# A change to a kernel

A Trainium2 kernel in raw Bass. Each change is traced through the code before it is run; then its result is given, and at the end why.

## The inputs

From the reference program:

~~~python
kernel_name = 'mk_prb_d2_jaxref_r4_50a30c'
~~~

The reference program's inputs, by name, type and shape:

~~~text
L0_attn_x: float32 [1, 4096, 256]
L0_attn_w_qkv: float32 [768, 256]
L0_attn_w_out: float32 [256, 256]
L0_attn_b_out: float32 [256]
L0_attn_proj: float32 [8, 32, 128]
L0_ffn_weight: float32 [256, 256]
L0_ffn_bias: float32 [256]
L1_attn_Wq: float32 [256, 256]
L1_attn_bq: float32 [256]
L1_attn_Wk: float32 [256, 256]
L1_attn_bk: float32 [256]
L1_attn_Wv: float32 [256, 256]
L1_attn_bv: float32 [256]
L1_attn_Wo: float32 [256, 256]
L1_attn_bo: float32 [256]
L1_attn_W1: float32 [256, 1024]
L1_attn_b1: float32 [1024]
L1_attn_W2: float32 [1024, 256]
L1_attn_b2: float32 [256]
L1_attn_g1: float32 [256]
L1_attn_beta1: float32 [256]
L1_attn_g2: float32 [256]
L1_attn_beta2: float32 [256]
L1_ffn_Wfc_s: float32 [256, 1024]
L1_ffn_bfc_s: float32 [1024]
L1_ffn_Wproj_s: float32 [1024, 256]
L1_ffn_bproj_s: float32 [256]
L1_ffn_Wr: float32 [256, 8]
L1_ffn_Wfc: float32 [8, 256, 1024]
L1_ffn_bfc: float32 [8, 1024]
L1_ffn_Wproj: float32 [8, 1024, 256]
L1_ffn_bproj: float32 [8, 256]
~~~

## The kernel

This version passes the check below. Parts that the changes do not touch are left out, as marked.

~~~python
from contextlib import ExitStack
import concourse.bass as bass
from concourse import mybir
f32 = mybir.dt.float32
bf16 = mybir.dt.bfloat16
u32 = mybir.dt.uint32
ALU = mybir.AluOpType
ACT = mybir.ActivationFunctionType
AX = mybir.AxisListType
P = 128
N_TOK = 4096
D = 256
DC = D // P
BLK = 512
NB = N_TOK // BLK
TPB = BLK // P
EPS = 1e-5
H0, HD0, F0 = 8, 32, 128
WIN = 32
QB = 32
FP6_MAX = 7.5
H1, HD1 = 16, 16
HG = 4
NG = H1 // HG
PARTS = 3
Q_PART = (0, 0, 1, 1, 0, 2)
K_PART = (0, 1, 0, 1, 2, 0)
ROWS = HD1 * len(Q_PART)
STACK = ROWS + PARTS
KT = N_TOK // P
KB = N_TOK // BLK
HID = 1024
HC = HID // P
NE = 8
def semaphores(nc, ctx, phase, names):
    return {n: ctx.enter_context(nc.semaphore(f"{phase}_{n}")) for n in names.split()}
class Chain:
    def __init__(self, eng, sem):
        self.eng, self.sem, self.base, self.n = eng, sem, 0, 0
    def step(self, ins):
        self.n += 1
        ins.then_inc(self.sem, 1)
        self.eng.wait_ge(self.sem, self.base + self.n)
    def mark(self, ins):
        self.n += 1
        ins.then_inc(self.sem, 1)
def wait_alone(eng, sem, value, spare):
    eng.wait_ge(sem, value)
    eng.sem_inc(spare, 1)
def start_at_one(eng, *sems):
    for s in sems:
        eng.sem_inc(s, 1)
def bcast(ap, n):
    return ap.unsqueeze(len(ap.shape)).to_broadcast(list(ap.shape) + [n])
A_USES = 28
D_USES = 28
BANKS = 4
FRONT_CHAIN = 58
def front(nc, io, scr):
    with ExitStack() as ctx:
        def sb(name, shape, dt=f32):
            return ctx.enter_context(nc.sbuf_tensor("f_" + name, shape, dt))
        S = semaphores(nc, ctx, "f", "w_load x_load x2_load tab_load consts ident_ok "
# ... lines 64 to 87 left out
        X = sb("X", [P, TPB, D])
        X2 = sb("X2", [P, TPB, D])
        XN = sb("XN", [P, TPB, D])
        XD = sb("XD", [P, TPB, D])
# ... lines 92 to 97 left out
        E = sb("E", [P, 2, BLK])
        R = sb("R", [P, 2, BLK])
        QP = sb("QP", [P, H0, 2, BLK])
        SW = sb("SW", [P, H0, TPB, P])
# ... lines 102 to 104 left out
        RES = sb("RES", [P, TPB, D])
        Z = sb("Z", [P, TPB, D])
# ... lines 107 to 109 left out
        rs = sb("rs", [P, 2, BLK])
        parts = sb("parts", [P, PARTS, 4, BLK], bf16)
        va = sb("va", [P, TPB, H1, 2 * HD1])
        st = sb("st", [P, TPB, 6])
# ... lines 114 to 121 left out
        ps = ctx.enter_context(nc.psum_tensor("f_ps", [P, 2 * BANKS, BLK], f32))
        def abank(u):
            return ps[:, u % BANKS, :]
        def dbank(u):
            return ps[:, BANKS + u % BANKS, :]
        A_XNT, A_XDT, A_QK, A_FEAT, A_XN1T, A_ZT = 0, 2, 4, 8, 24, 26
        D_V, D_WIN, D_ATT, D_OUT, D_GATE, D_QK, D_VA = 0, 2, 10, 14, 16, 18, 26
        block = ctx.enter_context(nc.Block())
        LOADS_W = 16
        @block.sync
        def _(sp):
# ... lines 133 to 156 left out
            def rows(t, i):
                return t[bass.ds(i * BLK, BLK), :].rearrange("(t p) c -> p t c", p=P)
            with sp.Fori(0, NB) as i:
                sp.wait_ge(S["xn_ready"], i * TPB + 1)
# ... lines 161 to 163 left out
                wait_alone(sp, S["d_drained"], i * D_USES + BANKS - 2, S["spare"])
                sp.dma_start(tab[:], io["rope"][:, :, bass.ds(i * BLK, BLK)]).then_inc(S["tab_load"], 16)
                sp.wait_ge(S["resid_ready"], (i + 1) * TPB + 1)
                sp.dma_start(rows(scr["resid"], i), RES[:]).then_inc(S["store_r"], 16)
                sp.dma_start(rows(scr["xn1"], i), XN1[:]).then_inc(S["store_r"], 16)
                sp.wait_ge(S["a_drained"], i * A_USES + DC + BANKS + A_XN1T + DC)
                sp.dma_start(scr["xn1T"][:, bass.ds(i * BLK, BLK)].rearrange("(c p) n -> p c n", p=P),
                             xn1T[:]).then_inc(S["store_t"], 16)
                sp.wait_ge(S["gates_ready"], i + 1)
                sp.dma_start(scr["gates"][bass.ds(i * BLK, BLK), :].rearrange("(t p) c -> p t c", p=P),
                             gates[:]).then_inc(S["store_g"], 16)
                sp.wait_ge(S["d_drained"], i * D_USES + BANKS + D_USES)
                sp.dma_start(scr["va"][bass.ds(i * BLK, BLK), :].rearrange("(t p) c -> p t c", p=P),
                             va[:].rearrange("p t h e -> p t (h e)")).then_inc(S["store_v"], 16)
                wait_alone(sp, S["lo_ready"], (i + 1) * 4 + 1, S["spare"])
                for n, name in enumerate(("qparts", "kparts")):
                    for r in range(PARTS):
                        sp.dma_start(
                            scr[name][r, :, bass.ds(i * BLK, BLK)].rearrange("(c p) n -> p c n", p=P),
                            parts[:, r, DC * n:DC * n + DC, :]).then_inc(S["store_p"], 16)
            sp.wait_ge(S["store_r"], NB * 32 + 1)
# ... lines 185 to 189 left out
        def _(pool):
            c = Chain(pool, S["pchain"])
            nc.gpsimd.memset(projp[:], 0.0).then_inc(S["consts"], 1)
            c.step(nc.gpsimd.memset(ident[:], 0.0))
            c.step(nc.gpsimd.affine_select(out=ident[:], in_=ident[:], compare_op=ALU.not_equal, fill=1.0,
                                           base=0, pattern=[[-1, P]], channel_multiplier=1))
            c.step(nc.gpsimd.memset(winmask[:], 1.0))
            wv3 = winmask[:].rearrange("p (w e) -> p w e", e=WIN)
            c.step(nc.gpsimd.affine_select(out=wv3, in_=wv3, compare_op=ALU.is_ge, fill=0.0,
                                           base=0, pattern=[[-WIN, P // WIN], [0, WIN]], channel_multiplier=1))
            c.step(nc.gpsimd.affine_select(out=wv3, in_=wv3, compare_op=ALU.is_ge, fill=0.0,
                                           base=WIN - 1, pattern=[[WIN, P // WIN], [0, WIN]], channel_multiplier=-1))
            nc.gpsimd.memset(ones32[:], 1.0)
            nc.gpsimd.memset(mhalf[:], -0.5)
            c.step(nc.gpsimd.memset(va[:], 0.0))
            c.step(nc.gpsimd.memset(va[:, :, :, HD1:HD1 + 1], 1.0))
            nc.gpsimd.memset(g1s[0][:], 0.0).then_inc(S["ident_ok"], 1)
            with pool.Fori(0, NB) as i:
                c.base, c.n = 7 + i * 2, 0
                for k in range(3):
                    pool.wait_ge(S["rstd_in"], i * 3 + k + 1)
                    nc.gpsimd.tensor_tensor(rstd[:], ve[:], mhalf[:], ALU.pow).then_inc(S["rstd_out"], 1)
                for m in range(4):
                    pool.wait_ge(S["d_drained"], i * D_USES + BANKS + D_QK + 2 * m + 2)
                    nc.gpsimd.tensor_tensor(rc[:, m, :], rc[:, m, :], rs[:, m % 2, :], ALU.add).then_inc(S["rot_ready"], 1)
                for m in range(4):
                    pool.wait_ge(S["hi_ready"], i * 4 + m + 1)
                    nc.gpsimd.tensor_tensor(rc[:, m, :], rc[:, m, :], parts[:, 0, m, :], ALU.subtract).then_inc(S["r1_ready"], 1)
                for m in range(4):
                    pool.wait_ge(S["mid_ready"], i * 4 + m + 1)
                    nc.gpsimd.tensor_tensor(parts[:, 2, m, :], rc[:, m, :], parts[:, 1, m, :], ALU.subtract).then_inc(S["lo_ready"], 1)
        @block.scalar
        def _(act):
            act.sem_inc(S["a_drained"], BANKS)
            act.sem_inc(S["feat"], 2)
            act.wait_ge(S["a_filled"], DC)
            for k in range(DC):
                nc.scalar.copy(wdT[:, k, :], abank(k)[:, 0:D]).then_inc(S["a_drained"], 1)
            with act.Fori(0, NB) as i:
                fil = i * A_USES + DC
                for k in range(DC):
                    act.wait_ge(S["a_filled"], fil + A_XNT + k + 1)
                    ins = nc.scalar.copy(xnT[:, k, :], abank(DC + A_XNT + k))
                    ins.then_inc(S["a_drained"], 1)
                for k in range(DC):
                    act.wait_ge(S["a_filled"], fil + A_XDT + k + 1)
                    nc.scalar.copy(xdT[:, k, :], abank(DC + A_XDT + k)).then_inc(S["a_drained"], 1)
                for k in range(2 * DC):
                    act.wait_ge(S["a_filled"], fil + A_QK + k + 1)
                    nc.scalar.copy(qkT[:, k, :], abank(DC + A_QK + k)).then_inc(S["a_drained"], 1)
                for u in range(2 * H0):
                    act.wait_ge(S["a_filled"], fil + A_FEAT + u + 1)
                    act.wait_ge(S["feat"], i * 2 * H0 + u + 1)
                    nc.scalar.activation(E[:, u % 2, :], abank(DC + A_FEAT + u), ACT.Exp)
                    nc.scalar.activation(R[:, u % 2, :], abank(DC + A_FEAT + u), ACT.Relu).then_inc(S["a_drained"], 1)
                for k in range(DC):
                    act.wait_ge(S["a_filled"], fil + A_XN1T + k + 1)
                    act.wait_ge(S["store_t"], i * 16 + 1)
                    nc.scalar.copy(xn1T[:, k, :], abank(DC + A_XN1T + k)).then_inc(S["a_drained"], 1)
                act.wait_ge(S["d_drained"], i * D_USES + BANKS + D_GATE + 2)
                nc.scalar.activation(gt[1][:], gt[0][:], ACT.Exp).then_inc(S["gate_e_out"], 1)
                for k in range(DC):
                    act.wait_ge(S["a_filled"], fil + A_ZT + k + 1)
                    nc.scalar.activation(zT[:, k, :], abank(DC + A_ZT + k), ACT.Identity,
                                         bias=be1c[:, k:k + 1], scale=g1c[:, k:k + 1]).then_inc(S["a_drained"], 1)
                act.wait_ge(S["store_p"], i * 96 + 1)
                for m in range(4):
                    act.wait_ge(S["rot_ready"], i * 4 + m + 1)
                    nc.scalar.copy(parts[:, 0, m, :], rc[:, m, :]).then_inc(S["hi_ready"], 1)
                for m in range(4):
                    act.wait_ge(S["r1_ready"], i * 4 + m + 1)
                    nc.scalar.copy(parts[:, 1, m, :], rc[:, m, :]).then_inc(S["mid_ready"], 1)
        @block.vector
        def _(dve):
            c = Chain(dve, S["chain"])
            V = nc.vector
            dve.sem_inc(S["d_drained"], BANKS)
            def fp6(src, dst, t1, t2, n):
                g = n // QB
                s3 = src.rearrange("p (g e) -> p g e", e=QB)
                t13 = t1.rearrange("p (g e) -> p g e", e=QB)
                c.step(V.tensor_reduce(sc[:, 0:g], s3, AX.X, ALU.max, apply_absolute_value=True))
                c.step(V.tensor_scalar(sc[:, 0:g], sc[:, 0:g], 1.0 / FP6_MAX, 1e-30, ALU.mult, ALU.max))
                c.step(V.reciprocal(isc[:, 0:g], sc[:, 0:g]))
                c.step(V.tensor_tensor(t13, s3, bcast(isc[:, 0:g], QB), ALU.mult))
                c.step(V.tensor_scalar(t2.bitcast(u32), t1.bitcast(u32), 0x7F800000, None, ALU.bitwise_and))
                c.step(V.tensor_scalar(t2, t2, 1.0, None, ALU.max))
                c.step(V.scalar_tensor_tensor(t1, t2, -1.5 * 2.0 ** -24, t1, ALU.mult, ALU.add))
                c.step(V.scalar_tensor_tensor(t1, t2, 1.5 * 2.0 ** 20, t1, ALU.mult, ALU.add))
# ... lines 279 to 300 left out
            with dve.Fori(0, NB) as i:
# ... lines 302 to 313 left out
                for u in range(2 * H0):
                    dve.wait_ge(S["a_drained"], i * A_USES + BANKS + DC + A_FEAT + u + 1)
                    ins = V.scalar_tensor_tensor(QP[:, u // 2, u % 2, :], E[:, u % 2, :], 1.0, R[:, u % 2, :],
                                                 ALU.min, ALU.add)
                    ins.then_inc(S["feat"], 1)
                for h in range(H0):
# ... lines 320 to 348 left out
                lg = dbank(D_GATE)[:, 0:TPB * NE].rearrange("p (t e) -> p t e", e=NE)
                c.step(V.tensor_reduce(g1s[0][:], lg, AX.X, ALU.max))
                V.tensor_tensor(gt[0][:], lg, bcast(g1s[0][:], NE), ALU.subtract).then_inc(S["d_drained"], 2)
                dve.wait_ge(S["gate_e_out"], i + 1)
                c.step(V.tensor_reduce(g1s[0][:], gt[1][:], AX.X, ALU.add))
                c.step(V.reciprocal(g1s[0][:], g1s[0][:]))
                c.step(V.tensor_tensor(gt[1][:], gt[1][:], bcast(g1s[0][:], NE), ALU.mult))
                for k, (src, one) in enumerate(((gt[1], gt[2]), (gt[3], gt[4]))):
                    c.step(V.tensor_reduce(g1s[1][:], src[:], AX.X, ALU.max))
                    c.step(V.tensor_tensor(one[:], src[:], bcast(g1s[1][:], NE), ALU.is_equal))
                    c.step(V.tensor_tensor(one[:], one[:], idxkey[:], ALU.mult))
                    c.step(V.tensor_reduce(g1s[2][:], one[:], AX.X, ALU.max))
                    c.step(V.tensor_tensor(one[:], one[:], bcast(g1s[2][:], NE), ALU.is_equal))
                    if k == 0:
                        c.step(V.scalar_tensor_tensor(gt[3][:], one[:], -2.0, src[:], ALU.mult, ALU.add))
                c.step(V.tensor_tensor(gt[2][:], gt[2][:], gt[4][:], ALU.add))
                c.step(V.tensor_tensor(gt[2][:], gt[2][:], gt[1][:], ALU.mult))
                c.step(V.tensor_reduce(g1s[1][:], gt[2][:], AX.X, ALU.add))
                c.step(V.reciprocal(g1s[1][:], g1s[1][:]))
                dve.wait_ge(S["store_g"], i * 16 + 1)
                V.tensor_tensor(gates[:], gt[2][:], bcast(g1s[1][:], NE), ALU.mult).then_inc(S["gates_ready"], 1)
                dve.wait_ge(S["tab_load"], 16 * i + 16)
                for m in range(4):
                    for s in range(2):
                        u = D_QK + 2 * m + s
                        dve.wait_ge(S["d_filled"], dfil + u + 1)
                        if s and m >= 2:
                            dve.wait_ge(S["rot_ready"], i * 4 + m - 1)
                        if m == 0 and s == 0:
                            dve.wait_ge(S["lo_ready"], i * 4 + 1)
                        dst = rs[:, m % 2, :] if s else rc[:, m, :]
                        V.scalar_tensor_tensor(dst, dbank(u), bqk[:, 2 * m + s:2 * m + s + 1], tab[:, s, :],
                                               ALU.add, ALU.mult).then_inc(S["d_drained"], 1)
# ... lines 382 to 390 left out
        def _(pe):
            T = nc.tensor
# ... lines 393 to 399 left out
            with pe.Fori(0, NB) as i:
                abase, dbase = i * A_USES + DC, i * D_USES
                def transposes(src, use, k):
                    pe.wait_ge(S["a_drained"], abase + use + k + 1)
                    for t in range(TPB):
                        last = T.transpose(abank(DC + use + k)[:, t * P:(t + 1) * P], src[:, t, k * P:(k + 1) * P], ident[:])
                    last.then_inc(S["a_filled"], 1)
                pe.wait_ge(S["xn_ready"], (i + 1) * TPB + 1)
                for k in range(DC):
                    transposes(XN, A_XNT, k)
                pe.wait_ge(S["xd_ready"], i + 1)
                for k in range(DC):
                    transposes(XD, A_XDT, k)
                for m in range(2 * DC):
                    pe.wait_ge(S["a_drained"], abase + A_QK + m + 1)
                    if m == 0:
                        pe.wait_ge(S["a_drained"], abase + BANKS + A_XNT + DC)
                    for k in range(DC):
                        last = T.matmul(abank(DC + A_QK + m), wqkv[:, k, m * P:(m + 1) * P], xnT[:, k, :],
                                        start=k == 0, stop=k == DC - 1)
                    last.then_inc(S["a_filled"], 1)
                for t in range(TPB):
                    if t % 2 == 0:
                        pe.wait_ge(S["d_drained"], dbase + D_V + t // 2 + 1)
                    for k in range(DC):
                        last = T.matmul(dbank(D_V + t // 2)[:, t % 2 * D:(t % 2 + 1) * D], xnT[:, k, t * P:(t + 1) * P],
                                        wqkv[:, k, 2 * D:3 * D], start=k == 0, stop=k == DC - 1)
                    if t % 2:
                        last.then_inc(S["d_filled"], 1)
                for u in range(2 * H0):
                    h, s = u // 2, u % 2
                    pe.wait_ge(S["a_drained"], abase + A_FEAT + u + 1)
                    if u == 0:
                        pe.wait_ge(S["a_drained"], abase + BANKS + A_QK + 2 * DC)
                    T.matmul(abank(DC + A_FEAT + u), projp[:, h, :], qkT[:, DC * s + h // 4, :],
                             start=True, stop=True).then_inc(S["a_filled"], 1)
                for h in range(H0):
                    pe.wait_ge(S["d_drained"], dbase + D_WIN + h + 1)
                    pe.wait_ge(S["feat"], i * 2 * H0 + 2 + 2 * h + 2)
                    for t in range(TPB):
                        last = T.matmul(dbank(D_WIN + h)[:, t * P:(t + 1) * P], QP[:, h, 1, t * P:(t + 1) * P],
                                        QP[:, h, 0, t * P:(t + 1) * P], start=True, stop=True)
                    last.then_inc(S["d_filled"], 1)
                pe.wait_ge(S["d_drained"], dbase + BANKS + D_WIN + H0)
                for k in range(DC):
                    pe.wait_ge(S["d_drained"], dbase + D_ATT + 2 * k + 2)
                    for s in range(2):
                        for t in range(TPB):
                            for j in range(4):
                                h = 4 * k + j
                                lhs = ones32[:] if s else v0[:, t, h * HD0:(h + 1) * HD0]
                                last = T.matmul(dbank(D_ATT + 2 * k + s)[j * HD0:(j + 1) * HD0, t * P:(t + 1) * P],
                                                lhs, SW[:, h, t, :], start=True, stop=True)
                        last.then_inc(S["d_filled"], 1)
                for t in range(TPB):
                    if t % 2 == 0:
                        pe.wait_ge(S["d_drained"], dbase + D_OUT + t // 2 + 1)
                    if t == 0:
                        pe.wait_ge(S["d_drained"], dbase + BANKS + D_ATT + 4)
                    for k in range(DC):
                        T.matmul(dbank(D_OUT + t // 2)[:, t % 2 * D:(t % 2 + 1) * D], attT[:, k, t * P:(t + 1) * P],
                                 wout[:, k, :], start=k == 0, stop=False)
                    for k in range(DC):
                        last = T.matmul(dbank(D_OUT + t // 2)[:, t % 2 * D:(t % 2 + 1) * D], xdT[:, k, t * P:(t + 1) * P],
                                        wdT[:, k, :], start=False, stop=k == DC - 1)
                    if t % 2:
                        last.then_inc(S["d_filled"], 1)
                pe.wait_ge(S["xn1_ready"], (i + 1) * TPB)
                for k in range(DC):
                    transposes(XN1, A_XN1T, k)
                pe.wait_ge(S["d_drained"], dbase + D_GATE + 2)
                pe.wait_ge(S["a_drained"], abase + BANKS + A_XN1T + DC)
                for t in range(TPB):
                    for k in range(DC):
                        last = T.matmul(dbank(D_GATE)[:, t * NE:(t + 1) * NE], xn1T[:, k, t * P:(t + 1) * P], wr[:, k, :],
                                        start=k == 0, stop=k == DC - 1)
                last.then_inc(S["d_filled"], 2)
                pe.wait_ge(S["z_ready"], (i + 1) * TPB)
                for k in range(DC):
                    transposes(Z, A_ZT, k)
                for m in range(4):
                    for s in range(2):
                        u = D_QK + 2 * m + s
                        pe.wait_ge(S["d_drained"], dbase + u + 1)
                        if u == D_QK:
                            pe.wait_ge(S["a_drained"], abase + BANKS + A_ZT + DC)
                        w0 = (m // 2) * 2 * D + s * D + (m % 2) * P
                        for k in range(DC):
                            last = T.matmul(dbank(u), wqk[:, k, w0:w0 + P], zT[:, k, :], start=k == 0, stop=k == DC - 1)
                        last.then_inc(S["d_filled"], 1)
                for t in range(TPB):
                    if t % 2 == 0:
                        pe.wait_ge(S["d_drained"], dbase + D_VA + t // 2 + 1)
                    for k in range(DC):
                        last = T.matmul(dbank(D_VA + t // 2)[:, t % 2 * D:(t % 2 + 1) * D], zT[:, k, t * P:(t + 1) * P],
                                        wv[:, k, :], start=k == 0, stop=k == DC - 1)
                    if t % 2:
                        last.then_inc(S["d_filled"], 1)
def layouts(a):
    import numpy as np
    c = np.ascontiguousarray
    swap = np.arange(D).reshape(-1, 2)[:, ::-1].reshape(-1)
    col = lambda v: c(v.reshape(-1, P).T)
    bq, bk = a["L1_attn_bq"], a["L1_attn_bk"]
    b8 = np.stack([x for b in (bq, bk) for m in range(DC) for x in (b[m * P:(m + 1) * P], b[swap][m * P:(m + 1) * P])], 1)
    freq = (1.0 / np.float32(10000.0) ** (np.arange(0, HD1, 2, dtype=np.float32) / np.float32(HD1))).astype(np.float32)
    ang = np.arange(N_TOK, dtype=np.float32)[None, :] * freq[:, None]
    pair = np.arange(P) % HD1 // 2
    sign = np.where(np.arange(P) % 2 == 0, -1.0, 1.0).astype(np.float32)
    rope = np.stack([np.cos(ang)[pair], np.sin(ang)[pair] * sign[:, None]], 1).astype(np.float32)
    return {
        "x": c(a["L0_attn_x"].reshape(N_TOK, D)),
        "wqkvT": c(a["L0_attn_w_qkv"].T), "woutT": c(a["L0_attn_w_out"].T),
        "proj": a["L0_attn_proj"], "b_out": a["L0_attn_b_out"],
        "ffn_w": a["L0_ffn_weight"], "ffn_bias": a["L0_ffn_bias"],
        "Wq": a["L1_attn_Wq"], "Wq_swap": c(a["L1_attn_Wq"][:, swap]),
        "Wk": a["L1_attn_Wk"], "Wk_swap": c(a["L1_attn_Wk"][:, swap]),
        "Wv": a["L1_attn_Wv"], "bv": a["L1_attn_bv"], "bqk": c(b8),
        "g1c": col(a["L1_attn_g1"]), "be1c": col(a["L1_attn_beta1"]),
        "Wr": a["L1_ffn_Wr"],
        "rope": c(rope), "idxkey": np.tile(np.arange(NE, 0, -1, dtype=np.float32), TPB),
        "Wo": a["L1_attn_Wo"], "bo": a["L1_attn_bo"],
        "W1": a["L1_attn_W1"], "b1c": col(a["L1_attn_b1"]), "W2": a["L1_attn_W2"], "b2": a["L1_attn_b2"],
        "g2c": col(a["L1_attn_g2"]), "be2c": col(a["L1_attn_beta2"]),
        "Wfc_s": a["L1_ffn_Wfc_s"], "bfc_s": col(a["L1_ffn_bfc_s"]),
        "Wproj_s": a["L1_ffn_Wproj_s"], "bproj_s": a["L1_ffn_bproj_s"],
        "Wfc": a["L1_ffn_Wfc"], "bfc": c(a["L1_ffn_bfc"].reshape(NE, HC, P).transpose(2, 0, 1)),
        "Wproj": a["L1_ffn_Wproj"], "bproj": a["L1_ffn_bproj"],
    }
def scratch(nc):
    def dram(name, shape, dt=f32):
        return nc.dram_tensor("scr_" + name, shape, dt).ap()
    return {
        "resid": dram("resid", (N_TOK, D)), "xn1": dram("xn1", (N_TOK, D)), "xn1T": dram("xn1T", (D, N_TOK)),
        "gates": dram("gates", (N_TOK, NE)), "va": dram("va", (N_TOK, H1 * 2 * HD1)),
        "qparts": dram("qparts", (PARTS, D, N_TOK), bf16), "kparts": dram("kparts", (PARTS, D, N_TOK), bf16),
        "att": dram("att", (N_TOK, D)),
    }
NM = HG * TPB * KB
MAX_UNITS = 28
SOFT_SCALE = float(HD1) ** -0.5
def attention(nc, io, scr):
    with ExitStack() as ctx:
        def sb(name, shape, dt=f32):
            return ctx.enter_context(nc.sbuf_tensor("a_" + name, shape, dt))
        def pb(name, shape, dt=f32):
            return ctx.enter_context(nc.psum_tensor("a_" + name, shape, dt))
        S = semaphores(nc, ctx, "a", "load0 load1 ones_ok ident_ok pchain chain qk_done exp_done av_done o_copied "
                 "chunk_done chunk_max negmax_ready negmaxT_done negmaxT_copied negmax_load outT_done "
                 "normed att_store spare")
        load = (S["load0"], S["load1"])
        LOADS = (NB + 1) * len(Q_PART) + 1
        KS = [sb(f"KS{j}", [STACK, HG, N_TOK], bf16) for j in range(2)]
        QS = [sb(f"QS{j}", [STACK, NB * HG * BLK], bf16) for j in range(2)]
        VG = [sb(f"VG{j}", [P, KT, HG * 2 * HD1]) for j in range(2)]
        PT = sb("PT", [P, 2, HG, BLK])
        MX = sb("MX", [P, NM])
        neg = sb("neg", [P, HG * TPB])
        negparts = sb("negparts", [P, PARTS, HG * TPB], bf16)
        negT = sb("negT", [PARTS * HG * TPB, P], bf16)
        OS = sb("OS", [P, BLK])
        rd = sb("rd", [P, TPB, HG])
        AO = sb("AO", [P, TPB, HG * HD1])
        identf = sb("identf", [P, P])
        identb = sb("identb", [P, P], bf16)
        ST = pb("ST", [P, HG, BLK])
        MP = pb("MP", [P, 2, BLK])
        OT = pb("OT", [P, BLK])
        TR = pb("TR", [P, BLK])
        negT_ps = TR[:].bitcast(bf16)[0:PARTS * HG * TPB, 0:P]
        block = ctx.enter_context(nc.Block())
        @block.gpsimd
        def _(pool):
            for j in range(2):
                nc.gpsimd.memset(KS[j][ROWS:STACK, :, :], 1.0).then_inc(S["ones_ok"], 1)
                pool.wait_ge(S["ones_ok"], j + 1)
            nc.gpsimd.memset(identf[:], 0.0).then_inc(S["pchain"], 1)
            pool.wait_ge(S["pchain"], 1)
            nc.gpsimd.affine_select(out=identf[:], in_=identf[:], compare_op=ALU.not_equal, fill=1.0,
                                    base=0, pattern=[[-1, P]], channel_multiplier=1).then_inc(S["pchain"], 1)
            pool.wait_ge(S["pchain"], 2)
            nc.gpsimd.tensor_copy(identb[:], identf[:]).then_inc(S["ident_ok"], 1)
        @block.sync
        def _(sp):
            start_at_one(sp, S["o_copied"], S["normed"], S["av_done"], S["outT_done"], S["att_store"])
            def load_group(G):
                j = G % 2
                for r in range(len(Q_PART)):
                    rows = slice(HD1 * r, HD1 * (r + 1))
                    heads = slice(G * HG * HD1, (G + 1) * HG * HD1)
                    for b in range(NB):
                        sp.dma_start(QS[j][rows, b * HG * BLK:(b + 1) * HG * BLK].rearrange("e (h n) -> e h n", h=HG),
                                     scr["qparts"][Q_PART[r], heads, b * BLK:(b + 1) * BLK].rearrange(
                                         "(h e) n -> e h n", e=HD1)).then_inc(load[j], 16)
                    sp.dma_start(KS[j][rows, :, :], scr["kparts"][K_PART[r], heads, :].rearrange(
                        "(h e) n -> e h n", e=HD1)).then_inc(load[j], 16)
                w = HG * 2 * HD1
                sp.dma_start(VG[j][:], scr["va"][:, G * w:(G + 1) * w].rearrange(
                    "(k p) c -> p k c", p=P)).then_inc(load[j], 16)
            def store_negmax(n, j, b):
                sp.wait_ge(S["negmaxT_copied"], n + 1)
                sp.dma_start(QS[j][ROWS:STACK, bass.ds(b * HG * BLK, HG * BLK)], negT[:]).then_inc(S["negmax_load"], 16)
            def store_out(n, G, b):
                sp.wait_ge(S["normed"], n + 1 + 1)
                sp.dma_start(scr["att"][bass.ds(b * BLK, BLK), G * HG * HD1:(G + 1) * HG * HD1].rearrange(
                    "(t p) c -> p t c", p=P), AO[:]).then_inc(S["att_store"], 16)
            load_group(0)
            load_group(1)
            store_negmax(0, 0, 0)
            for G in range(NG):
                if 1 <= G < NG - 1:
                    sp.wait_ge(S["av_done"], G * NB * KT + 1)
                    load_group(G + 1)
                with sp.Fori(0, NB - 1) as b:
                    store_negmax(G * NB + b + 1, G % 2, b + 1)
                    store_out(G * NB + b, G, b)
                if G < NG - 1:
                    store_negmax((G + 1) * NB, 1 - G % 2, 0)
                store_out(G * NB + NB - 1, G, NB - 1)
            sp.wait_ge(S["att_store"], NG * NB * 16 + 1)
        @block.tensor
        def _(pe):
            T = nc.tensor
            def max_chunk(n, j, b, m):
                h, t, kb = m // (TPB * KB), m // KB % TPB, m % KB
                pe.wait_ge(S["chunk_max"], n * NM + max(m - 1, 0))
                T.matmul(MP[:, m % 2, :], QS[j][0:ROWS, bass.ds((b * HG + h) * BLK + t * P, P)],
                         KS[j][0:ROWS, h, kb * BLK:(kb + 1) * BLK], start=True, stop=True).then_inc(S["chunk_done"], 1)
            def negmax_transpose(n):
                wait_alone(pe, S["negmax_ready"], n + 1, S["spare"])
                T.transpose(negT_ps, negparts[:].rearrange("p r c -> p (r c)"), identb[:]).then_inc(S["negmaxT_done"], 1)
            def weigh(n, j, u):
                pe.wait_ge(S["exp_done"], 2 * (n * KT + u + 1))
                if u == 0:
                    pe.wait_ge(S["o_copied"], n + 1)
                for h in range(HG):
                    w = slice(h * 2 * HD1, (h + 1) * 2 * HD1)
                    last = T.matmul(OT[w, :], VG[j][:, u, w], PT[:, u % 2, h, :], start=u == 0, stop=u == KT - 1)
                last.then_inc(S["av_done"], 1)
            def one_block(G, b, ahead):
                n, j, m = G * NB + b, G % 2, 0
                pe.wait_ge(S["negmax_load"], 16 * (n + 1))
                for u in range(KT):
                    until = min(NM, (u + 1) * NM // MAX_UNITS)
                    for half in range(2):
                        if u:
                            pe.wait_ge(S["exp_done"], 2 * (n * KT + u) - 1 + half)
                        for h in (2 * half, 2 * half + 1):
                            last = T.matmul(ST[:, h, :], KS[j][:, h, u * P:(u + 1) * P],
                                            QS[j][:, bass.ds((b * HG + h) * BLK, BLK)], start=True, stop=True)
                        last.then_inc(S["qk_done"], 1)
                        if ahead:
                            stop = until if half else (m + until) // 2
                            while m < stop:
                                max_chunk(n + 1, *ahead, m)
                                m += 1
                    if u:
                        weigh(n, j, u - 1)
                    if ahead and u == KT - 2:
                        negmax_transpose(n + 1)
                weigh(n, j, KT - 1)
                pe.wait_ge(S["o_copied"], n + 1 + 1)
                pe.wait_ge(S["normed"], n + 1)
                if ahead:
                    pe.wait_ge(S["negmaxT_copied"], n + 2)
                for t in range(TPB):
                    last = T.transpose(TR[:, t * P:(t + 1) * P], OS[:, t * P:(t + 1) * P], identf[:])
                last.then_inc(S["outT_done"], 1)
            pe.wait_ge(S["ident_ok"], 1)
            pe.wait_ge(S["ones_ok"], 2)
            pe.wait_ge(load[0], LOADS * 16)
            for m in range(NM):
                max_chunk(0, 0, 0, m)
            negmax_transpose(0)
            for G in range(NG):
                with pe.Fori(0, NB - 1) as b:
                    one_block(G, b, (G % 2, b + 1))
                if G < NG - 1:
                    pe.wait_ge(load[1 - G % 2], LOADS * 16 * ((G + 1) // 2 + 1))
                    one_block(G, NB - 1, (1 - G % 2, 0))
                else:
                    one_block(G, NB - 1, None)
        @block.scalar
        def _(act):
            with act.Fori(0, NG * NB) as n:
                for u in range(KT):
                    for half in range(2):
                        act.wait_ge(S["qk_done"], 2 * (n * KT + u) + half + 1)
                        if half == 0:
                            act.wait_ge(S["av_done"], n * KT + max(u - 1, 0) + 1)
                        nc.scalar.activation(PT[:, u % 2, 2 * half:2 * half + 2, :], ST[:, 2 * half:2 * half + 2, :],
                                             ACT.Exp, scale=SOFT_SCALE).then_inc(S["exp_done"], 1)
                act.wait_ge(S["av_done"], (n + 1) * KT + 1)
                act.wait_ge(S["outT_done"], n + 1)
                nc.scalar.copy(OS[:], OT[:]).then_inc(S["o_copied"], 1)
        @block.vector
        def _(dve):
            V = nc.vector
            c = Chain(dve, S["chain"])
            FIRST, STEPS = 6, 7
            def maxima(n, base):
                c.base, c.n = base, 0
                for m in range(NM):
                    dve.wait_ge(S["chunk_done"], n * NM + m + 1)
                    V.reduce_max(MX[:, m:m + 1], MP[:, m % 2, :], AX.X).then_inc(S["chunk_max"], 1)
                dve.wait_ge(S["chunk_max"], (n + 1) * NM)
                c.step(V.reduce_max(neg[:], MX[:].rearrange("p (c k) -> p c k", k=KB), AX.X))
                c.step(V.tensor_scalar(neg[:], neg[:], -1.0, None, ALU.mult))
                for r in range(PARTS - 1):
                    c.step(V.tensor_copy(negparts[:, r, :], neg[:]))
                    c.step(V.tensor_tensor(neg[:], neg[:], negparts[:, r, :], ALU.subtract))
                V.tensor_copy(negparts[:, PARTS - 1, :], neg[:]).then_inc(S["negmax_ready"], 1)
                dve.wait_ge(S["negmaxT_done"], n + 1)
                V.tensor_copy(negT[:], negT_ps).then_inc(S["negmaxT_copied"], 1)
            def normalise(n):
                dve.wait_ge(S["outT_done"], n + 1 + 1)
                o4 = TR[:].rearrange("p (t h e) -> p t h e", t=TPB, h=HG)
                c.step(V.reciprocal(rd[:], o4[:, :, :, HD1]))
                dve.wait_ge(S["att_store"], n * 16 + 1)
                V.tensor_tensor(AO[:].rearrange("p t (h e) -> p t h e", h=HG), o4[:, :, :, 0:HD1],
                                bcast(rd[:], HD1), ALU.mult).then_inc(S["normed"], 1)
            maxima(0, 0)
            assert c.n == FIRST
            with dve.Fori(0, NG * NB - 1) as n:
                maxima(n + 1, FIRST + n * STEPS)
                normalise(n)
                assert c.n == STEPS
            c.base, c.n = FIRST + (NG * NB - 1) * STEPS, 0
            normalise(NG * NB - 1)
FF_A_USES = 12
FF_D_USES = 4
FF_CHAIN = 12
def tail(nc, io, scr):
    with ExitStack() as ctx:
        acc = ctx.enter_context(nc.sbuf_tensor("t_acc", [P, NB * TPB, D], f32))
        xT = ctx.enter_context(nc.sbuf_tensor("t_xT", [P, DC, N_TOK], f32))
        gates = ctx.enter_context(nc.sbuf_tensor("t_gates", [P, NB * TPB, NE], f32))
        xT_load = ctx.enter_context(nc.semaphore("t_xT_load"))
        feed_forward(nc, io, scr, acc, xT, gates, xT_load)
        experts(nc, io, acc, xT, gates, xT_load)
def feed_forward(nc, io, scr, acc, xT, gates, xT_load):
    with ExitStack() as ctx:
        def sb(name, shape, dt=f32):
            return ctx.enter_context(nc.sbuf_tensor("p_" + name, shape, dt))
        S = semaphores(nc, ctx, "p", "w_load in_load pchain chain ident_ok a_filled a_drained d_filled d_drained "
                 "rstd_in rstd_out z_ready acc_done spare")
        wo = sb("wo", [P, DC, D])
        w1 = sb("w1", [P, DC, HID])
        w2 = sb("w2", [P, HC, D])
        b1c = sb("b1c", [P, HC])
        g2c = sb("g2c", [P, DC])
        be2c = sb("be2c", [P, DC])
        bob = sb("bob", [P, D])
        b2b = sb("b2b", [P, D])
        ident = sb("ident", [P, P])
        mhalf = sb("mhalf", [P, TPB])
        ATT = sb("ATT", [P, TPB, D])
        XN1 = sb("XN1", [P, TPB, D])
        RES = sb("RES", [P, TPB, D])
        Y = sb("Y", [P, TPB, D])
        attT = sb("attT", [P, DC, BLK])
        zT = sb("zT", [P, DC, BLK])
        hT = sb("hT", [P, HC, BLK])
        st = sb("st", [P, TPB, 6])
        mv = sb("mv", [P, TPB, 2])
        ve = sb("ve", [P, TPB])
        rstd = sb("rstd", [P, TPB])
        ps = ctx.enter_context(nc.psum_tensor("p_ps", [P, 2 * BANKS, BLK], f32))
        def abank(u):
            return ps[:, u % BANKS, :]
        def dbank(u):
            return ps[:, BANKS + u % BANKS, :]
        A_ATT, A_Z, A_H = 0, DC, 2 * DC
        D_WO, D_W2 = 0, 2
        weights = (
            (wo[:], io["Wo"].rearrange("(c p) n -> p c n", p=P)),
            (w1[:], io["W1"].rearrange("(c p) n -> p c n", p=P)),
            (w2[:], io["W2"].rearrange("(c p) n -> p c n", p=P)),
            (b1c[:], io["b1c"]), (g2c[:], io["g2c"]), (be2c[:], io["be2c"]),
            (bob[:], io["bo"].partition_broadcast(P)), (b2b[:], io["b2"].partition_broadcast(P)),
        )
        block = ctx.enter_context(nc.Block())
        @block.sync
        def _(sp):
            start_at_one(sp, S["acc_done"])
            def rows(t, i):
                return t[bass.ds(i * BLK, BLK), :].rearrange("(t p) c -> p t c", p=P)
            for dst, src in weights:
                sp.dma_start(dst, src).then_inc(S["w_load"], 16)
            with sp.Fori(0, NB) as i:
                sp.wait_ge(S["acc_done"], i * TPB + 1)
                sp.dma_start(ATT[:], rows(scr["att"], i)).then_inc(S["in_load"], 16)
                sp.dma_start(XN1[:], rows(scr["xn1"], i)).then_inc(S["in_load"], 16)
                sp.dma_start(RES[:], rows(scr["resid"], i)).then_inc(S["in_load"], 16)
            sp.dma_start(xT[:], scr["xn1T"].rearrange("(c p) n -> p c n", p=P)).then_inc(xT_load, 16)
            sp.dma_start(gates[:], scr["gates"].rearrange("(t p) e -> p t e", p=P)).then_inc(xT_load, 16)
        @block.gpsimd
        def _(pool):
            nc.gpsimd.memset(ident[:], 0.0).then_inc(S["pchain"], 1)
            pool.wait_ge(S["pchain"], 1)
            nc.gpsimd.affine_select(out=ident[:], in_=ident[:], compare_op=ALU.not_equal, fill=1.0,
                                    base=0, pattern=[[-1, P]], channel_multiplier=1).then_inc(S["ident_ok"], 1)
            nc.gpsimd.memset(mhalf[:], -0.5).then_inc(S["pchain"], 1)
            pool.wait_ge(S["pchain"], 2)
            with pool.Fori(0, NB) as i:
                pool.wait_ge(S["rstd_in"], i + 1)
                nc.gpsimd.tensor_tensor(rstd[:], ve[:], mhalf[:], ALU.pow).then_inc(S["rstd_out"], 1)
        @block.scalar
        def _(act):
            act.sem_inc(S["a_drained"], BANKS)
            act.wait_ge(S["w_load"], 16 * len(weights))
            with act.Fori(0, NB) as i:
                fil = i * FF_A_USES
                for k in range(DC):
                    act.wait_ge(S["a_filled"], fil + A_ATT + k + 1)
                    nc.scalar.copy(attT[:, k, :], abank(A_ATT + k)).then_inc(S["a_drained"], 1)
                for k in range(DC):
                    act.wait_ge(S["a_filled"], fil + A_Z + k + 1)
                    nc.scalar.activation(zT[:, k, :], abank(A_Z + k), ACT.Identity,
                                         bias=be2c[:, k:k + 1], scale=g2c[:, k:k + 1]).then_inc(S["a_drained"], 1)
                for m in range(HC):
                    act.wait_ge(S["a_filled"], fil + A_H + m + 1)
                    nc.scalar.activation(hT[:, m, :], abank(A_H + m), ACT.Relu,
                                         bias=b1c[:, m:m + 1]).then_inc(S["a_drained"], 1)
        @block.vector
        def _(dve):
            V = nc.vector
            c = Chain(dve, S["chain"])
            dve.sem_inc(S["d_drained"], BANKS)
            dve.wait_ge(S["w_load"], 16 * len(weights))
            with dve.Fori(0, NB) as i:
                c.base, c.n = i * FF_CHAIN, 0
                dve.wait_ge(S["in_load"], (i + 1) * 48)
                b2 = lambda b: b[:].unsqueeze(1).to_broadcast([P, 2, D])
                for u in range(2):
                    dve.wait_ge(S["d_filled"], i * FF_D_USES + D_WO + u + 1)
                    V.tensor_tensor(Y[:, 2 * u:2 * u + 2, :], dbank(D_WO + u).rearrange("p (t n) -> p t n", t=2),
                                    b2(bob), ALU.add).then_inc(S["d_drained"], 1)
                    dve.wait_ge(S["d_drained"], i * FF_D_USES + BANKS + D_WO + u + 1)
                    c.mark(V.tensor_tensor(RES[:, 2 * u:2 * u + 2, :], RES[:, 2 * u:2 * u + 2, :],
                                           Y[:, 2 * u:2 * u + 2, :], ALU.add))
                    c.step(V.tensor_tensor(Y[:, 2 * u:2 * u + 2, :], Y[:, 2 * u:2 * u + 2, :],
                                           XN1[:, 2 * u:2 * u + 2, :], ALU.add))
                for t in range(TPB):
                    c.mark(V.bn_stats(st[:, t, :], Y[:, t, :]))
                wait_alone(dve, S["chain"], c.base + c.n, S["spare"])
                for t in range(TPB):
                    c.mark(V.bn_aggr(mv[:, t, :], st[:, t, :]))
                dve.wait_ge(S["chain"], c.base + c.n)
                V.tensor_scalar(ve[:], mv[:, :, 1], EPS, None, ALU.add).then_inc(S["rstd_in"], 1)
                dve.wait_ge(S["rstd_out"], i + 1)
                for t in range(TPB):
                    V.tensor_scalar(Y[:, t, :], Y[:, t, :], mv[:, t, 0:1], rstd[:, t:t + 1],
                                    ALU.subtract, ALU.mult).then_inc(S["z_ready"], 1)
                for u in range(2):
                    dve.wait_ge(S["d_filled"], i * FF_D_USES + D_W2 + u + 1)
                    dst = acc[:, bass.ds(i * TPB + 2 * u, 2), :]
                    V.tensor_tensor(dst, dbank(D_W2 + u).rearrange("p (t n) -> p t n", t=2),
                                    RES[:, 2 * u:2 * u + 2, :], ALU.add).then_inc(S["d_drained"], 1)
                    dve.wait_ge(S["d_drained"], i * FF_D_USES + BANKS + D_W2 + u + 1)
                    V.tensor_tensor(dst, dst, b2(b2b), ALU.add).then_inc(S["acc_done"], 2)
                assert c.n == FF_CHAIN, c.n
        @block.tensor
        def _(pe):
            T = nc.tensor
# ... lines 865 to 868 left out
                def transposes(src, use, k):
                    pe.wait_ge(S["a_drained"], abase + use + k + 1)
                    for t in range(TPB):
                        last = T.transpose(abank(use + k)[:, t * P:(t + 1) * P], src[:, t, k * P:(k + 1) * P], ident[:])
                    last.then_inc(S["a_filled"], 1)
# ... lines 874 to 905 left out
def experts(nc, io, acc, xT, gates, xT_load):
    with ExitStack() as ctx:
        def sb(name, shape, dt=f32):
            return ctx.enter_context(nc.sbuf_tensor("m_" + name, shape, dt))
        S = semaphores(nc, ctx, "m", "load0 load1 up_done hid_ready down_done down_read acc_done out_store spare")
        load = (S["load0"], S["load1"])
        WF = [sb(f"WF{j}", [P, DC, HID]) for j in range(2)]
        WP = [sb(f"WP{j}", [P, HC, D]) for j in range(2)]
        BF = [sb(f"BF{j}", [P, HC]) for j in range(2)]
        BP = [sb(f"BP{j}", [P, D]) for j in range(2)]
        hT = sb("hT", [P, HC, BLK])
        tmp = sb("tmp", [P, 2, D])
        UP = ctx.enter_context(nc.psum_tensor("m_up", [P, BANKS, BLK], f32))
        DN = ctx.enter_context(nc.psum_tensor("m_dn", [P, BANKS, BLK], f32))
        LOADS = 4
        block = ctx.enter_context(nc.Block())
        @block.sync
        def _(sp):
            start_at_one(sp, S["hid_ready"], S["down_read"], S["acc_done"])
            def fetch(j, wf, wp, bf, bp):
                sp.dma_start(WF[j][:], wf.rearrange("(c p) n -> p c n", p=P)).then_inc(load[j], 16)
                sp.dma_start(WP[j][:], wp.rearrange("(c p) n -> p c n", p=P)).then_inc(load[j], 16)
                sp.dma_start(BF[j][:], bf).then_inc(load[j], 16)
                sp.dma_start(BP[j][:], bp.partition_broadcast(P)).then_inc(load[j], 16)
            def fetch_routed(j, e):
                one = bass.ds(e, 1)
                fetch(j, io["Wfc"][one, :, :].rearrange("o k n -> (o k) n"),
                      io["Wproj"][one, :, :].rearrange("o k n -> (o k) n"),
                      io["bfc"][:, one, :].rearrange("p o c -> p (o c)"),
                      io["bproj"][one, :].rearrange("o n -> (o n)"))
            fetch_routed(0, 0)
            with sp.Fori(0, NE // 2 - 1) as g:
                sp.wait_ge(S["acc_done"], 2 * g * NB * TPB + 1)
                fetch_routed(1, 2 * g + 1)
                sp.wait_ge(S["acc_done"], (2 * g + 1) * NB * TPB + 1)
                fetch_routed(0, 2 * g + 2)
            sp.wait_ge(S["acc_done"], (NE - 2) * NB * TPB + 1)
            fetch_routed(1, NE - 1)
            sp.wait_ge(S["acc_done"], (NE - 1) * NB * TPB + 1)
            fetch(0, io["Wfc_s"], io["Wproj_s"], io["bfc_s"], io["bproj_s"])
            with sp.Fori(0, NB) as b:
                sp.wait_ge(S["acc_done"], (NE * NB + b + 1) * TPB + 1)
                sp.dma_start(io["out"][bass.ds(b * BLK, BLK), :].rearrange("(t p) c -> p t c", p=P),
                             acc[:, bass.ds(b * TPB, TPB), :]).then_inc(S["out_store"], 16)
            sp.wait_ge(S["out_store"], NB * 16)
        def n_of(e, b):
            return e * NB + b
        @block.tensor
        def _(pe):
            T = nc.tensor
            pe.wait_ge(xT_load, 32)
            def expert(j, e):
                with pe.Fori(0, NB) as b:
                    n = n_of(e, b)
                    def up(m):
                        if m < BANKS:
                            pe.wait_ge(S["hid_ready"], n * HC + 1)
                        else:
                            pe.wait_ge(S["hid_ready"], n * HC + m - BANKS + 1 + 1)
                        for k in range(DC):
                            last = T.matmul(UP[:, m % BANKS, :], WF[j][:, k, m * P:(m + 1) * P],
                                            xT[:, k, bass.ds(b * BLK, BLK)], start=k == 0, stop=k == DC - 1)
                        last.then_inc(S["up_done"], 1)
                    def down(m):
                        pe.wait_ge(S["hid_ready"], n * HC + m + 1 + 1)
                        for t in range(TPB):
                            if m == 0:
                                pe.wait_ge(S["down_read"], n * TPB + 1)
                            last = T.matmul(DN[:, t, 0:D], hT[:, m, t * P:(t + 1) * P], WP[j][:, m, :],
                                            start=m == 0, stop=m == HC - 1)
                            if m == HC - 1:
                                last.then_inc(S["down_done"], 1)
                    up(0)
                    for m in range(1, HC):
                        up(m)
                        down(m - 1)
                    down(HC - 1)
            with pe.Fori(0, NE // 2) as g:
                for j in range(2):
                    wait_alone(pe, load[j], (g + 1) * 16 * LOADS, S["spare"])
                    expert(j, 2 * g + j)
            pe.wait_ge(load[0], (NE // 2 + 1) * 16 * LOADS)
            expert(0, NE)
        @block.scalar
        def _(act):
            def expert(j, e):
                with act.Fori(0, NB) as b:
                    n = n_of(e, b)
                    for m in range(HC):
                        act.wait_ge(S["up_done"], n * HC + m + 1)
                        nc.scalar.activation(hT[:, m, :], UP[:, m % BANKS, :], ACT.Gelu_apprx_tanh,
                                             bias=BF[j][:, m:m + 1]).then_inc(S["hid_ready"], 1)
            with act.Fori(0, NE // 2) as g:
                for j in range(2):
                    wait_alone(act, load[j], (g + 1) * 16 * LOADS, S["spare"])
                    expert(j, 2 * g + j)
            act.wait_ge(load[0], (NE // 2 + 1) * 16 * LOADS)
            expert(0, NE)
        @block.vector
        def _(dve):
            V = nc.vector
            dve.wait_ge(xT_load, 32)
            def expert(j, e, routed):
                with dve.Fori(0, NB) as b:
                    n = n_of(e, b)
                    for t in range(TPB):
                        dve.wait_ge(S["down_done"], n * TPB + t + 1)
                        V.tensor_tensor(tmp[:, t % 2, :], DN[:, t, 0:D], BP[j][:], ALU.add).then_inc(S["down_read"], 1)
                        dve.wait_ge(S["down_read"], n * TPB + t + 1 + 1)
                        a = acc[:, bass.ds(b * TPB + t, 1), :].rearrange("p o c -> p (o c)")
                        if routed:
                            g = gates[:, bass.ds(b * TPB + t, 1), bass.ds(e, 1)].rearrange("p o c -> p (o c)")
                            V.scalar_tensor_tensor(a, tmp[:, t % 2, :], g, a, ALU.mult, ALU.add).then_inc(S["acc_done"], 1)
                        else:
                            V.tensor_tensor(a, tmp[:, t % 2, :], a, ALU.add).then_inc(S["acc_done"], 1)
            with dve.Fori(0, NE // 2) as g:
                for j in range(2):
                    wait_alone(dve, load[j], (g + 1) * 16 * LOADS, S["spare"])
                    expert(j, 2 * g + j, True)
            dve.wait_ge(load[0], (NE // 2 + 1) * 16 * LOADS)
            expert(0, NE, False)
def program(nc, io):
    scr = scratch(nc)
    front(nc, io, scr)
    attention(nc, io, scr)
    tail(nc, io, scr)
def kernel(**inputs):
    import numpy as np
    import concourse.bacc as bacc
    from concourse.bass_utils import run_bass_kernel_spmd
    nc = bacc.Bacc("TRN2", target_bir_lowering=False, num_devices=1)
    arrays = layouts({name: np.asarray(a) for name, a in inputs.items()})
    io = {name: nc.dram_tensor(name, a.shape, mybir.dt.from_np(a.dtype), kind="ExternalInput").ap()
          for name, a in arrays.items()}
    io["out"] = nc.dram_tensor("out", (N_TOK, D), f32, kind="ExternalOutput").ap()
    program(nc, io)
    result = run_bass_kernel_spmd(nc, [arrays], core_ids=[0])
    return result.results[0]["out"].reshape(1, N_TOK, D)
~~~

## The check

Each version is built for the chip and then run in the instruction-level simulator with its race detector on. The run must end, and the outputs must be finite and agree with the reference within bounds. A version can fail by a data race, a semaphore race, a deadlock, NaN or inf, wrong values, a read of memory that it has not written, or a refusal by the build. The simulator fills memory that was never written with NaN and refuses most reads of bytes that still belong to an earlier tile.

## Change 1, to the kernel above

~~~diff
--- before.py
+++ after.py
@@ -536,6 +536,7 @@
         "att": dram("att", (N_TOK, D)),
     }
 NM = HG * TPB * KB
+MAX_BANKS = 3
 MAX_UNITS = 28
 SOFT_SCALE = float(HD1) ** -0.5
 def attention(nc, io, scr):
@@ -563,10 +564,10 @@
         identf = sb("identf", [P, P])
         identb = sb("identb", [P, P], bf16)
         ST = pb("ST", [P, HG, BLK])
-        MP = pb("MP", [P, 2, BLK])
+        MP = pb("MP", [P, MAX_BANKS, BLK])
         OT = pb("OT", [P, BLK])
-        TR = pb("TR", [P, BLK])
-        negT_ps = TR[:].bitcast(bf16)[0:PARTS * HG * TPB, 0:P]
+        TR = MP[:, 0, :]
+        negT_ps = MP[:, 1, :].bitcast(bf16)[0:PARTS * HG * TPB, 0:P]
         block = ctx.enter_context(nc.Block())
         @block.gpsimd
         def _(pool):
@@ -622,8 +623,11 @@
             T = nc.tensor
             def max_chunk(n, j, b, m):
                 h, t, kb = m // (TPB * KB), m // KB % TPB, m % KB
-                pe.wait_ge(S["chunk_max"], n * NM + max(m - 1, 0))
-                T.matmul(MP[:, m % 2, :], QS[j][0:ROWS, bass.ds((b * HG + h) * BLK + t * P, P)],
+                if m == 0:
+                    pe.wait_ge(S["normed"], n)
+                if m >= MAX_BANKS:
+                    pe.wait_ge(S["chunk_max"], n * NM + m - MAX_BANKS + 1)
+                T.matmul(MP[:, m % MAX_BANKS, :], QS[j][0:ROWS, bass.ds((b * HG + h) * BLK + t * P, P)],
                          KS[j][0:ROWS, h, kb * BLK:(kb + 1) * BLK], start=True, stop=True).then_inc(S["chunk_done"], 1)
             def negmax_transpose(n):
                 wait_alone(pe, S["negmax_ready"], n + 1, S["spare"])
@@ -640,7 +644,7 @@
                 n, j, m = G * NB + b, G % 2, 0
                 pe.wait_ge(S["negmax_load"], 16 * (n + 1))
                 for u in range(KT):
-                    until = min(NM, (u + 1) * NM // MAX_UNITS)
+                    chunks = [min(NM, (3 * u + k + 1) * NM // (3 * MAX_UNITS)) for k in range(3)]
                     for half in range(2):
                         if u:
                             pe.wait_ge(S["exp_done"], 2 * (n * KT + u) - 1 + half)
@@ -648,20 +652,18 @@
                             last = T.matmul(ST[:, h, :], KS[j][:, h, u * P:(u + 1) * P],
                                             QS[j][:, bass.ds((b * HG + h) * BLK, BLK)], start=True, stop=True)
                         last.then_inc(S["qk_done"], 1)
-                        if ahead:
-                            stop = until if half else (m + until) // 2
-                            while m < stop:
-                                max_chunk(n + 1, *ahead, m)
-                                m += 1
+                        while ahead and m < chunks[half]:
+                            max_chunk(n + 1, *ahead, m)
+                            m += 1
                     if u:
                         weigh(n, j, u - 1)
+                    while ahead and m < chunks[2]:
+                        max_chunk(n + 1, *ahead, m)
+                        m += 1
                     if ahead and u == KT - 2:
                         negmax_transpose(n + 1)
                 weigh(n, j, KT - 1)
                 pe.wait_ge(S["o_copied"], n + 1 + 1)
-                pe.wait_ge(S["normed"], n + 1)
-                if ahead:
-                    pe.wait_ge(S["negmaxT_copied"], n + 2)
                 for t in range(TPB):
                     last = T.transpose(TR[:, t * P:(t + 1) * P], OS[:, t * P:(t + 1) * P], identf[:])
                 last.then_inc(S["outT_done"], 1)
@@ -701,7 +703,7 @@
                 c.base, c.n = base, 0
                 for m in range(NM):
                     dve.wait_ge(S["chunk_done"], n * NM + m + 1)
-                    V.reduce_max(MX[:, m:m + 1], MP[:, m % 2, :], AX.X).then_inc(S["chunk_max"], 1)
+                    V.reduce_max(MX[:, m:m + 1], MP[:, m % MAX_BANKS, :], AX.X).then_inc(S["chunk_max"], 1)
                 dve.wait_ge(S["chunk_max"], (n + 1) * NM)
                 c.step(V.reduce_max(neg[:], MX[:].rearrange("p (c k) -> p c k", k=KB), AX.X))
                 c.step(V.tensor_scalar(neg[:], neg[:], -1.0, None, ALU.mult))
~~~

### Trace

1. The hunks, in order.
- `MAX_BANKS = 3` is a new constant.
- `MP` grows from 2 to 3 banks. `TR` stops being its own PSUM tensor and becomes `MP[:, 0, :]`. `negT_ps` becomes a bf16 view of `MP[:, 1, :]`.
- `max_chunk`: the wait on `chunk_max` starts at m = 3, a wait `normed >= n` comes at m = 0, and the bank is `m % 3`.
- `one_block`: `until` becomes three stops in `chunks`, and chunks are also issued after `weigh`.
- The end of `one_block` loses `wait_ge(S["normed"], n + 1)` and `wait_ge(S["negmaxT_copied"], n + 2)`.
- `maxima` reads `MP[:, m % MAX_BANKS, :]`.

2. Space and operands. `ST` has 4 banks, `MP` 3, `OT` 1: 8 x 2048 = 16384 bytes per partition, exactly PSUM. `TR[:, t * P:(t + 1) * P]` slices an access pattern, as `abank(...)[:, ...]` does. The bf16 view is cut to 48 partitions and 128 columns, 256 bytes at the start of bank 1. TensorE writes it and VectorE reads it, both legal. Each matmul or transpose stays within one bank.

3. Chunk counts. NM = 4*4*8 = 128. At u = 0, `chunks` is 128//84 = 1, 256//84 = 3, 384//84 = 4. At u = 13 the last stop is 42*128//84 = 64. At u = 27 it is 84*128//84 = 128. All 128 chunks are issued by u = 27, before `negmax_transpose` at u = 30.

4. Reuse inside one pass. Chunk 3 writes bank 0 after `chunk_max >= n*128 + 1`, so chunk 0 has been read. Chunk 64 writes bank 1 after n*128 + 62, so chunk 61 (bank 1) has been read. Chunk 127 writes bank 1 after n*128 + 125, so chunk 124 (bank 1) has been read. VectorE reads the same `m % 3`. These match.

5. Do chunks 0, 1, 2 of pass N find their banks free? They run in block N-1. Bank 2 last held chunk 125 of pass N-1. VectorE waits `chunk_max >= (n + 1) * NM` before its final reductions and `negmax_ready`, and PE waits `negmax_ready` before the transpose of pass N-1. Bank 2 is free. Bank 1 last held `negT_ps` of pass N-1. Block N-1 opens with `negmax_load >= 16*N`, a DMA issued only after `negmaxT_copied >= N`. Bank 1 is free.

6. Bank 0 for chunk 0 of pass N last held `TR` of block N-2. `normed` starts at 1 and `normalise(k)` takes it to k + 2. The wait `normed >= N` therefore means `normalise(N-2)` is done. For N = 1 the starting increment meets it, and for N = 0 the value is 0. This closes bank 0 for the chunks.

7. Does the m = 0 wait make a cycle? In block 5 chunk 0 belongs to pass 6 and needs `normalise(4)`. VectorE runs `maxima(5)` and then `normalise(4)`. `maxima(5)` needs `negmaxT_done >= 6`, given in block 4 at u = 30, and `normalise(4)` needs `outT_done >= 6`, given at the end of block 4. Its `att_store` wait needs store 3, issued after `normalise(3)`. Nothing there waits on block 5, so there is no cycle.

8. `negmax_transpose(n + 1)` writes bank 1 at u = 30. It waits `negmax_ready >= n + 2`, after every `reduce_max` of that pass. Chunk 127's read of bank 1 is over.

9. The removed wait on `negmaxT_copied`. The output transposes now write bank 0 while VectorE may still copy `negT_ps` from bank 1. The Trainium skill's PSUM page places collisions per bank and quadrant, so different banks do not collide. Later reuse of bank 1 is step 5. This removal closes.

10. The removed wait `normed >= n + 1`: what now orders `T.transpose(TR...)` of block n after `normalise(n-1)`, which reads `TR`? In a block with `ahead`, PE has already run `max_chunk(n + 1, ..., 0)` with `pe.wait_ge(S["normed"], n + 1)`, exactly the removed value. Blocks 0 to 30 are covered. Block 7 passes `(1, 0)` at a group boundary and is covered as well.

11. Block 31 is `one_block(3, 7, None)`. `while ahead and ...` issues no chunk, so no `normed` wait occurs in it. The last one on PE was in block 30 with value 31, which means `normalise(29)`. The previous contents of bank 0 are block 30's transposes, read by `normalise(30)`: `c.step(V.reciprocal(rd[:], o4[:, :, :, HD1]))`, then the `tensor_tensor` into `AO`.

12. Could another wait in block 31 carry that order?
- `negmax_load >= 512` follows the `negT` copy at the end of `maxima(31)`. VectorE runs `maxima(31)` and only then `normalise(30)`, so this wait precedes the reads.
- `exp_done` comes from ScalarE, whose waits are `qk_done`, `av_done` and `outT_done`, all PE increments.
- `o_copied >= 33` needs ScalarE's copy for block 31, which waits `outT_done >= 32`: block 30's transposes, not VectorE's reading of them.
- SP waits `normed >= 32` in `store_out(30)`, but raises only `att_store`, which PE never waits on.
- No load in group 3 is waited on by PE.
No path leads from `normalise(30)` to PE before the last four transposes.

13. Consequence. The last transposes write `MP[:, 0, :]` while VectorE's reads of the same bank in `normalise(30)` are ordered by nothing. `normalise(30)` may also be delayed by `att_store >= 481`. With ordinary timings a whole block of 32 key tiles lies between them, so values would likely be right, but that is elapsed time and no semaphore. It is a write after read, with a same-bank conflict possible.

14. The other side: `normalise(31)` waits `outT_done >= 33`, after the transposes have written, so its data is complete if the earlier read is over. `OS` and `OT` keep their waits. `negT` is rewritten for pass n+1 only after PE has passed `negmax_load` of pass n. No further gap appears on `OS`, `OT` or `negT`.

15. Weighing. Space, bank rotation, chunk counts and progress all close. The one fault is the final block: the new `normed` wait lives in `max_chunk`, which block 31 never calls, so the writes to `TR` lose their order against `normalise(30)`. A detector that works by semaphore order would report this on any schedule, before any value goes wrong. The remaining chance of a pass is a detector that sees only accesses close in time. The forecast is a data race on PSUM bank 0 of `MP` at the end of the attention phase.

Verdict before the run: it fails with a data race (chance of passing: 14 in 100).

### Result

The version failed with a data race.

~~~text
PsumBankConflict: PSUM bank conflict (core 0): PE WRITE(a_MP) and the earlier DVE READ(a_MP) both use PSUM bank 4, partitions 0-31, and nothing orders them: the earlier instruction is DVE instruction #5385 and engine PE is only synchronized with DVE instructions through #5383.
Prior Instruction I-10280 : DVE TensorTensor wait:S[a_att_store]>=R[DVE_tmp_10277] out=[dt.float32@a_AO_set:[[256, 128], [1, 256]]] in=[dt.float32@a_MP_set:[[1536, 128], [32, 16], [1, 16]], dt.float32@a_rd_set:[[16, 128], [1, 16], [0, 16]]] op=AluOpType.mult  update:S[a_normed]++1
Current Instruction I-9003 :  PE Matmult wait:S[a_o_copied]>=33 out=[dt.float32@a_MP_set:[[1536, 128], [1, 128]]] in=[dt.float32@a_identf_set:[[128, 128], [1, 128]], dt.float32@a_OS_set:[[512, 128], [1, 128]]] start_tensor_calc=True stop_tensor_calc=True is_transpose=True tile_size=(128, 128) tile_position=(0, 0) 
~~~

## Trying a fix

Steps 11 to 13 found this fault. PE I-9003, with `o_copied>=33`, is an output transpose of block 31; DVE I-10280 (#5385) is the `tensor_tensor` of `normalise(30)`. Bank 4 is `MP[:, 0, :]`, and PE is synchronized only through #5383. Block 31 needs `normed >= 32`.

~~~diff
--- before.py
+++ after.py
@@ -665,4 +665,6 @@
                 weigh(n, j, KT - 1)
                 pe.wait_ge(S["o_copied"], n + 1 + 1)
+                if not ahead:
+                    pe.wait_ge(S["normed"], n + 1)
                 for t in range(TPB):
                     last = T.transpose(TR[:, t * P:(t + 1) * P], OS[:, t * P:(t + 1) * P], identf[:])
~~~

In block 31 the wait asks for `normed >= 32`: the starting increment plus `normalise(0)` to `normalise(30)`, so both reads of bank 0 are over before the transposes. `normalise(30)` needs block 30's `outT_done` and an earlier store, nothing later from PE, so no cycle forms. `normalise(31)` raises the count only after those transposes. Earlier blocks keep the wait in `max_chunk`, and no space changes. A hidden fault in the tail remains the small risk. Chance of passing: 95 in 100.

The patched version passed the check.

The run confirms that the wait in block 31 supplies the missing order, though the patched version was not run on a chip. The patch cures the fault and keeps the three banks and the earlier `normed` wait of the other blocks. It gives up only the last transposes' freedom to start before `normalise(30)` ends. Restoring the deleted line for all blocks would also serve; in blocks with `ahead` it would repeat the wait in `max_chunk`.

## Why change 1 failed

The Trainium skill's PSUM page gives the rule: two engines on one PSUM bank and quadrant need an order. Before the change, the unconditional `pe.wait_ge(S["normed"], n + 1)` protected `TR`.

On a chip the missing order is real too, but block 31's 32 key tiles normally lie between the read and the write. Harm needs `normalise(30)` to be very late, for instance on `att_store >= 481`. Not run.

The trace in hindsight. The forecast was right, and by the true cause. Steps 11 and 12 decided it, and both hold in what they conclude. One phrase of step 12 is loose: `av_done` and `outT_done` also get a starting increment from SP, which gives no order after `normalise(30)`. The pass of the patched version supports steps 5 to 9 on bank rotation, the `negmaxT_copied` removal and progress, since that version keeps those lines. Step 13's view that values would likely be right was not tested. None of these steps rested on left-out lines.

To carry over. When a wait is moved from an unconditional place into a helper that runs only while there is work ahead, trace the last iteration, where the helper is not called, and look for another wait that orders the reuse of the memory, here a PSUM bank.
